# A change to a kernel

A Trainium2 kernel in raw Bass for eight cores. Each change is traced through the code before it is run; then its result is given, and at the end why.

## The inputs

From the reference program:

~~~python
kernel_name = 'mk_xattn_seq_d2_seqx_r4_f3e587'
~~~

The reference program's inputs, by name, type and shape, before any split over the cores:

~~~text
x: float32 [16, 128, 512]
ctx_2048: float32 [16, 128, 512]
mask_1x1xSxS2_fc1: float32 [1, 1, 128, 128]
mask_Bx1xSxS2_ff1: float32 [16, 1, 128, 128]
mask_BxS2_bf1: bool [16, 128]
L0_xattn_ln1_s: float32 [512]
L0_xattn_ln1_b: float32 [512]
L0_xattn_w_qkv: float32 [512, 1536]
L0_xattn_b_qkv: float32 [1536]
L0_xattn_w_ao: float32 [512, 512]
L0_xattn_b_ao: float32 [512]
L0_xattn_ln2_s: float32 [512]
L0_xattn_ln2_b: float32 [512]
L0_xattn_w_q: float32 [512, 512]
L0_xattn_b_q: float32 [512]
L0_xattn_w_kv: float32 [512, 1024]
L0_xattn_b_kv: float32 [1024]
L0_xattn_w_co: float32 [512, 512]
L0_xattn_b_co: float32 [512]
L0_xattn_ln3_s: float32 [512]
L0_xattn_ln3_b: float32 [512]
L0_xattn_w1: float32 [512, 2048]
L0_xattn_b1: float32 [2048]
L0_xattn_w2: float32 [2048, 512]
L0_xattn_b2: float32 [512]
L1_xattn_ln1_w: float32 [512]
L1_xattn_ln1_b: float32 [512]
L1_xattn_q_w: float32 [512, 512]
L1_xattn_q_b: float32 [512]
L1_xattn_k_w: float32 [512, 512]
L1_xattn_k_b: float32 [512]
L1_xattn_v_w: float32 [512, 512]
L1_xattn_v_b: float32 [512]
L1_xattn_cproj_w: float32 [512, 512]
L1_xattn_cproj_b: float32 [512]
L1_xattn_ln2_w: float32 [512]
L1_xattn_ln2_b: float32 [512]
L1_xattn_fc_w: float32 [512, 2048]
L1_xattn_fc_b: float32 [2048]
L1_xattn_proj_w: float32 [2048, 512]
L1_xattn_proj_b: float32 [512]
~~~

## The kernel

This version passes the check below.

~~~python
from contextlib import ExitStack
import numpy as np
import concourse.bass as bass
from concourse import mybir
F32 = mybir.dt.float32
F32R = mybir.dt.float32r
U8 = mybir.dt.uint8
ALU = mybir.AluOpType
ACT = mybir.ActivationFunctionType
P = 128
CORES = 8
BATCH, S, D = 16, 128, 512
NB = BATCH // CORES
TOK = NB * S
NH, HD = 16, 32
KC = D // P
HALF = KC // 2
HJ = P // HD
F = 2048
HC = F // P
TAIL = 4
TILES = NB * KC
EPS = 1e-5
SCALE = float(HD) ** -0.5
NEG = 10000.0
BIG = 3.4028234663852886e38
PACE = {("K", 0): 1, ("K", 1): 2, ("K", 2): 1, ("Q", 0): 1, ("S", 0): 1, ("O", 1): 2, ("Z", 4): 1,
        "V": 2, "H": 2, "F": 1, "G": 2}
EARLY = 4
STAGES = 6
SLOTS = 16
LEAD, LATE_LEAD = 11, 13
LOAD_LAG = 2
KEY_LAG = 1
FIRST_OUT = 4
FIRST_SUM = 5
TURN_LAG = 4
EXP_LAG = 1
SUM_LAG = 2
ALTERNATE = 30
PROBS = 6
S_BANKS, T_BANKS, P_BANKS = 3, 3, 2
QK_RING, H_RING, H_TMP, ROWS_RING, PT_RING = 4, 6, 4, 3, 2
def scores_and_context(a, fillers):
    steps = []
    for i in range(2, TILES + TURN_LAG):
        steps += fillers.get(i, []) + ([("S", a, i)] if i < TILES else [])
        t = i - TURN_LAG
        steps += ([("T", a, t)] if t >= 0 else []) + ([("A", a, t - 1)] if t >= 1 else [])
        steps += [("O", a, 0)] if t == FIRST_OUT else []
    return steps + fillers.get("context", []) + [("A", a, TILES - 1), ("O", a, 1)] + fillers.get("norm", [])
def norm_turn(l):
    return [("Z", l, b) for b in range(NB)]
def mlp(m):
    steps = [("H", m, 0), ("H", m, 1), ("H", m, 2)]
    for i in range(HC - TAIL):
        steps += [("F", m, i), ("H", m, i + 3)]
    return steps + [("H", m, HC - 1)] + [("G", m, b) for b in range(NB)]
SCHEDULE = (
    norm_turn(0) + [("K", 1, 0), ("K", 1, 1)]
    + [("K", 0, 0), ("Q", 0, 0), ("K", 0, 1), ("Q", 0, 1), ("K", 0, 2), ("K", 0, 3), ("S", 0, 0), ("Q", 0, 2),
       ("S", 0, 1), ("Q", 0, 3)]
    + scores_and_context(0, {3: [("V", 0, 0)], 4: [("V", 0, 1)], 6: [("K", 1, 2)], "context": [("K", 1, 3)],
                             "norm": [("V", 1, 0), ("Z", 1, 0), ("Z", 1, 1), ("V", 1, 1)]})
    + [("Q", 1, 0), ("Q", 1, 1), ("S", 1, 0), ("S", 1, 1), ("Q", 1, 2), ("Q", 1, 3)]
    + scores_and_context(1, {"norm": [("V", 2, 0), ("Z", 2, 0), ("Z", 2, 1), ("V", 2, 1)]})
    + mlp(0) + [("K", 2, 0), ("K", 2, 1)] + norm_turn(3) + [("K", 2, 2), ("K", 2, 3)]
    + [("Q", 2, 0), ("Q", 2, 1), ("S", 2, 0), ("S", 2, 1), ("Q", 2, 2), ("Q", 2, 3)]
    + scores_and_context(2, {"norm": [("Z", 4, 0), ("Z", 4, 1)]})
    + mlp(1))
AT = {step: n for n, step in enumerate(SCHEDULE)}
CHUNKS, FIRST_USE, LAST_USE = [], [], []
for _n, (_kind, _a, _i) in enumerate(SCHEDULE):
    _new = ([(_kind, _a, _i)] if _kind in "KQHF" else
            [(_kind, _a, _c) for _c in range(KC)] if _kind in "VO" and ("chunks", _kind, _a) not in AT else
            [("F", _a, HC - TAIL + _c) for _c in range(TAIL)] if _kind == "G" and _i == 0 else [])
    if _kind in "VO":
        AT[("chunks", _kind, _a)] = _n
    CHUNKS += _new
    FIRST_USE += [_n] * len(_new)
    LAST_USE += [AT[_kind, _a, NB - 1] if _kind in "VOG" else _n] * len(_new)
CHUNK = {name: n for n, name in enumerate(CHUNKS)}
def order(kinds):
    return [s for s in SCHEDULE if s[0] in kinds]
P_FILLS = []
for _s in SCHEDULE:
    if _s[0] in "KQVO":
        P_FILLS.append(_s)
    elif _s[0] == "F" and _s[2] == 0:
        P_FILLS += [("G", _s[1], _b) for _b in range(NB)]
S_FILLS = order("HS")
T_FILLS = []
for _s in SCHEDULE:
    if _s[0] == "T":
        T_FILLS.append(_s)
    elif _s[0] == "Z":
        T_FILLS += [(*_s, _half) for _half in range(2)]
QK = order("KQ")
VALUES = order("V")
SUMS = order("OG")
HIDDEN = order("H")
SHARES = order("F")
TILE = [("S", a, i) for a in range(3) for i in range(TILES)]
NORMS = [(l, b) for l in range(5) for b in range(NB)]
ROWS = [("V", 0), ("O", 0), ("V", 1), ("O", 1), ("V", 2), ("G", 0), ("O", 2), ("G", 1)]
ROW_LOADS = {("Z", 1, 0): [("O", 1)], ("Q", 1, 0): [("V", 2)], ("S", 1, 0): [("G", 0)], ("H", 0, 4): [("O", 2)],
             ("Q", 2, 0): [("G", 1)]}
BLOCKS = [("O", 0), ("O", 1), ("G", 0), ("O", 2), ("G", 1)]
VECTORS = [f"{n}{l}" for l in range(5) for n in ("ln_s", "ln_b")] + [f"bk{a}" for a in range(3)] \
    + [f"b1_{m}" for m in range(2)] + [f"bq{a}" for a in range(3)]
COL, N_COLS = {}, 0
for _v in VECTORS:
    COL[_v] = N_COLS
    N_COLS += HC if _v.startswith("b1_") else KC
def nth(order_of, name):
    return order_of.index(name) + 1
def lo_on_pool(n):
    return n % 2 == 1 if n < ALTERNATE else SCHEDULE[SPLIT_AT[n]][0] not in "HF"
def los(n, pool):
    return sum(lo_on_pool(k) == pool for k in range(n + 1))
def plan_splits():
    plan, done = {-1: range(EARLY)}, EARLY
    for s, (kind, a, i) in enumerate(SCHEDULE):
        pace = PACE.get(kind, PACE.get((kind, i if kind == "O" else a), 0))
        used = sum(f <= s for f in FIRST_USE)
        left = next((n for n, last in enumerate(LAST_USE) if last >= s), len(CHUNKS))
        needed = sum(f <= s + 2 for f in FIRST_USE)
        lead = LEAD if s < AT["O", 0, 1] else LATE_LEAD
        upto = min(len(CHUNKS), max(min(used + lead, left + SLOTS, done + pace), needed))
        plan[s] = range(done, max(done, upto))
        done = plan[s].stop
    return plan
SPLITS = plan_splits()
def due_splits(step):
    return SPLITS[step]
SPLIT_AT = {n: s for s in range(-1, len(SCHEDULE)) for n in due_splits(s)}
def due_loads(step):
    def target(s):
        lag = min(LOAD_LAG, s // 6)
        return min(len(CHUNKS), due_splits(s - lag).stop + STAGES) if s >= 0 else STAGES
    return range(target(step - 1) if step >= 0 else 0, target(step))
def softmax_at(step, lag):
    kind, a, i = step
    if kind == "S" and i >= lag:
        return [("S", a, i - lag)]
    if kind == "T" and i + TURN_LAG in range(TILES, TILES + lag):
        return [("S", a, i + TURN_LAG - lag)]
    return []
def build(nc, a, out):
    ctx = ExitStack()
    with ctx:
        def sb(name, shape, dt=F32):
            return ctx.enter_context(nc.sbuf_tensor(name, shape, dt))
        def psum(name):
            return ctx.enter_context(nc.psum_tensor(name, [P, 512], F32))
        def sem(name):
            return ctx.enter_context(nc.semaphore(name))
        w_stage = sb("w_stage", [P, STAGES, D])
        w_hi = sb("w_hi", [P, SLOTS, D], F32R)
        w_lo = sb("w_lo", [P, SLOTS, D], F32R)
        x = sb("x", [P, NB, D])
        z = sb("z", [P, NB, D])
        src_tmp = sb("src_tmp", [P, NB, KC, S])
        src_hi = sb("src_hi", [P, KC, TOK], F32R)
        src_lo = sb("src_lo", [P, KC, TOK], F32R)
        ctx_hi, ctx_lo = src_hi, src_lo
        enc_hi = sb("enc_hi", [P, KC, TOK], F32R)
        enc_lo = sb("enc_lo", [P, KC, TOK], F32R)
        qh_hi = sb("qh_hi", [P, H_RING, TOK], F32R)
        qh_lo = sb("qh_lo", [P, H_RING, TOK], F32R)
        qk_tmp = sb("qk_tmp", [P, QK_RING, TOK])
        k_dense = sb("k_dense", [P, 2, KC, 2, TOK], F32R)
        k_diag = sb("k_diag", [P, KC, 2, NB, HJ * S], F32R)
        v = sb("v", [P, 2, NB, D])
        probs = sb("probs", [P, PROBS, HJ * S])
        probsT = sb("probsT", [P, PT_RING, HJ * S])
        enc_raw = probs[:, 0:2, :].rearrange("p i (c t) -> p (i c) t", t=TOK)
        h_tmp = probs[:, 2:4, :].rearrange("p i (c t) -> p (i c) t", t=TOK)
        mask0 = sb("mask0", [P, S])
        mask0_add = sb("mask0_add", [P, S])
        mask1 = sb("mask1", [P, NB, S])
        mask1_add = sb("mask1_add", [P, NB, S])
        keys = sb("keys", [P, NB, S], U8)
        keys_add = sb("keys_add", [P, NB, S])
        cols = sb("cols", [P, N_COLS])
        rows = sb("rows", [P, ROWS_RING, D])
        ident = sb("ident", [P, P])
        bn = sb("bn", [P, NB, 6])
        stats = sb("stats", [P, NB, 2])
        var_eps = sb("var_eps", [P, NB])
        rstd = sb("rstd", [P, NB])
        minus_half = sb("minus_half", [P, 1])
        mn = sb("mn", [P, len(TILE), HJ])
        sums = sb("sums", [P, len(TILE), HJ])
        rsum = sb("rsum", [P, len(TILE), HJ])
        s_banks = [psum(f"s_bank{i}") for i in range(S_BANKS)]
        t_banks = [psum(f"t_bank{i}") for i in range(T_BANKS)]
        p_banks = [psum(f"p_bank{i}") for i in range(P_BANKS)]
        w_loaded = [sem(f"w_loaded{i}") for i in range(STAGES)]
        x_loaded = [sem(f"x_loaded{b}") for b in range(NB)]
        enc_loaded = sem("enc_loaded")
        cols_loaded = sem("cols_loaded")
        masks_loaded = sem("masks_loaded")
        rows_loaded = [sem(f"rows_loaded{i}") for i in range(ROWS_RING)]
        k_placed = [sem(f"k_placed{c}") for c in range(KC)]
        stored = sem("stored")
        ident_done = sem("ident_done")
        zeros_done = sem("zeros_done")
        cols_scaled = sem("cols_scaled")
        mask_terms = sem("mask_terms")
        w_hi_done = sem("w_hi_done")
        w_lo_dve = sem("w_lo_dve")
        w_lo_pool = sem("w_lo_pool")
        enc_hi_done = sem("enc_hi_done")
        enc_lo_done = sem("enc_lo_done")
        p_full = sem("p_full")
        s_full = sem("s_full")
        h_full = sem("h_full")
        f_used = sem("f_used")
        z_full = sem("z_full")
        t_full = sem("t_full")
        av_full = sem("av_full")
        ln_step = sem("ln_step")
        var_done = sem("var_done")
        rstd_done = sem("rstd_done")
        half_done = sem("half_done")
        z_done = sem("z_done")
        src_act = sem("src_act")
        src_dve = sem("src_dve")
        src_hi_done = sem("src_hi_done")
        src_lo_first = sem("src_lo_first")
        src_lo_last = sem("src_lo_last")
        qk_done = sem("qk_done")
        qk_hi_done = sem("qk_hi_done")
        qk_lo_done = sem("qk_lo_done")
        v_done = sem("v_done")
        masked = sem("masked")
        min_done = sem("min_done")
        exp_done = sem("exp_done")
        rsum_done = sem("rsum_done")
        pt_done = sem("pt_done")
        probs_done = sem("probs_done")
        ctx_hi_done = sem("ctx_hi_done")
        ctx_lo_done = sem("ctx_lo_done")
        res_biased = sem("res_biased")
        sum_done = sem("sum_done")
        h_done = sem("h_done")
        h_hi_done = sem("h_hi_done")
        h_lo_done = sem("h_lo_done")
        def p_bank(fill):
            return p_banks[P_FILLS.index(fill) % P_BANKS]
        def s_bank(fill):
            return s_banks[S_FILLS.index(fill) % S_BANKS]
        def t_bank(fill):
            return t_banks[T_FILLS.index(fill) % T_BANKS]
        def chunk_split(n):
            return (w_lo_pool, los(n, True)) if lo_on_pool(n) else (w_lo_dve, los(n, False))
        def chunk_used(n):
            kind, g, i = CHUNKS[n]
            if kind in "KQ":
                return p_full, nth(P_FILLS, (kind, g, i))
            if kind in "VO":
                return p_full, nth(P_FILLS, (kind, g, NB - 1))
            if kind == "H":
                return h_full, nth(HIDDEN, (kind, g, i))
            if i < HC - TAIL:
                return f_used, nth(SHARES, (kind, g, i))
            return p_full, nth(P_FILLS, ("G", g, NB - 1))
        def p_taken(fill):
            if fill[0] in "KQ":
                return qk_done, nth(QK, fill)
            if fill[0] == "V":
                return v_done, nth(VALUES, fill)
            return sum_done, nth(SUMS, fill)
        def s_taken(fill):
            if fill[0] == "H":
                return h_done, nth(HIDDEN, fill)
            return mask_read(TILE.index(fill))
        def mask_read(t):
            return (masked, t + 1) if t < 2 * TILES else (min_done, HJ * (t + 1))
        def t_taken(fill):
            if fill[0] == "Z":
                return src_taken(*fill[1:])
            return ctx_lo_done, TILES * fill[1] + fill[2] + 1
        def src_taken(l, b, half):
            if b == NB - 1 and half:
                return src_dve, l + 1
            return src_act, (2 * NB - 1) * l + 2 * b + half + 1
        def src_split(l, b):
            return (src_lo_last, l + 1) if b == NB - 1 else (src_lo_first, (NB - 1) * l + b + 1)
        def k_order(g, c):
            return nth(QK, ("K", g, c))
        def batch(b):
            return slice(b * S, (b + 1) * S)
        def block(c):
            return slice(c * P, (c + 1) * P)
        def row_loaded(key):
            k = ROWS.index(key)
            return rows_loaded[k % ROWS_RING], 16 * (k // ROWS_RING + 1)
        def row(key):
            return rows[:, ROWS.index(key) % ROWS_RING, :]
        blk = ctx.enter_context(nc.Block())
        @blk.sync
        def _(sp):
            def load_weights(step):
                for n in due_loads(step):
                    if n >= STAGES:
                        sp.wait_ge(*chunk_split(n - STAGES))
                    sp.dma_start(w_stage[:, n % STAGES, :], a["weights"][n]).then_inc(w_loaded[n % STAGES], 16)
            def load_row(key):
                k = ROWS.index(key)
                if k >= ROWS_RING:
                    old = ROWS[k - ROWS_RING]
                    if old[0] == "V":
                        sp.wait_ge(v_done, nth(VALUES, ("V", old[1], NB - 1)))
                    else:
                        sp.wait_ge(res_biased, NB * nth(BLOCKS, old))
                sp.dma_start(rows[:, k % ROWS_RING, :], a["rows"][k:k + 1, :].to_broadcast([P, D]))\
                    .then_inc(rows_loaded[k % ROWS_RING], 16)
            def place_keys(g, c):
                sp.wait_ge(qk_lo_done, k_order(g, c))
                if g:
                    sp.wait_ge(s_full, TILES * (g - 1) + KC * (NB - 1) + c + 1)
                else:
                    sp.wait_ge(zeros_done, 2)
                for j in range(HJ):
                    part = slice(j * HD, (j + 1) * HD)
                    sp.dma_start(k_diag[part, c, :, :, batch(j)].bitcast(F32),
                                 k_dense[part, g % 2, c, :, :].bitcast(F32).rearrange("p e (b k) -> p e b k", b=NB))\
                        .then_inc(k_placed[c], 16)
            for b in range(NB):
                sp.dma_start(x[:, b, :], a["x"][b]).then_inc(x_loaded[b], 16)
            sp.dma_start(w_stage[:, 0, :], a["weights"][0]).then_inc(w_loaded[0], 16)
            sp.dma_start(enc_raw, a["enc"]).then_inc(enc_loaded, 16)
            sp.dma_start(cols[:], a["cols"]).then_inc(cols_loaded, 16)
            for n in due_loads(-1)[1:]:
                sp.dma_start(w_stage[:, n, :], a["weights"][n]).then_inc(w_loaded[n], 16)
            for key in ROWS[:ROWS_RING]:
                load_row(key)
            key_due = {}
            for g in range(3):
                for c in range(KC):
                    at = max(AT["K", g, c], AT["S", g - 1, KC * (NB - 1) + c] if g else 0)
                    key_due.setdefault(at + KEY_LAG, []).append((g, c))
            for n, step in enumerate(SCHEDULE):
                for g, c in key_due.get(n, []):
                    place_keys(g, c)
                load_weights(n)
                if step == ("K", 1, 0):
                    sp.dma_start(mask0[:], a["mask0"]).then_inc(masks_loaded, 16)
                    sp.dma_start(mask1[:], a["mask1"]).then_inc(masks_loaded, 16)
                    sp.dma_start(keys[:], a["keys"].rearrange("(o b) k -> o b k", o=1).to_broadcast([P, NB, S]))\
                        .then_inc(masks_loaded, 16)
                for key in ROW_LOADS.get(step, []):
                    load_row(key)
            for b in range(NB):
                sp.wait_ge(sum_done, len(SUMS) - NB + b + 1)
                sp.dma_start(out[b], x[:, b, :]).then_inc(stored, 16)
            sp.wait_ge(stored, 16 * NB)
        @blk.tensor
        def _(pe):
            def await_bank(fills, banks, taken, fill):
                n = fills.index(fill)
                if n >= banks:
                    pe.wait_ge(*taken(fills[n - banks]))
            def await_all(signals):
                for signal in signals:
                    pe.wait_ge(*signal)
            def columns(dst, n, hi, lo, lo_ready):
                pe.wait_ge(*chunk_split(n))
                w = n % SLOTS
                for c in range(KC):
                    nc.tensor.matmul(dst, w_hi[:, w, block(c)], hi[:, c, :], start=(c == 0), stop=False)
                for c in range(KC):
                    nc.tensor.matmul(dst, w_lo[:, w, block(c)], hi[:, c, :], start=False, stop=False)
                await_all(lo_ready)
                for c in range(KC):
                    last = nc.tensor.matmul(dst, w_hi[:, w, block(c)], lo[:, c, :], start=False, stop=(c == KC - 1))
                return last
            def rows_product(dst, n, hi, lo, first, final):
                pe.wait_ge(*chunk_split(n))
                w = n % SLOTS
                nc.tensor.matmul(dst, hi, w_hi[:, w, :], start=first, stop=False)
                nc.tensor.matmul(dst, hi, w_lo[:, w, :], start=False, stop=False)
                return nc.tensor.matmul(dst, lo, w_hi[:, w, :], start=False, stop=final)
            def source_of(kind, g):
                if g and kind in "KV":
                    return enc_hi, enc_lo, [(enc_hi_done, KC)], [(enc_lo_done, KC)]
                l = g if kind != "H" else (2, 4)[g]
                l = 3 if kind != "H" and g == 2 else l
                return src_hi, src_lo, [(src_hi_done, NB * (l + 1))], [src_split(l, b) for b in range(NB)]
            def keys_queries(step):
                kind, g, c = step
                hi, lo, hi_ready, lo_ready = source_of(kind, g)
                await_all(hi_ready)
                await_bank(P_FILLS, P_BANKS, p_taken, step)
                columns(p_bank(step)[:, 0:TOK], CHUNK[step], hi, lo, lo_ready).then_inc(p_full, 1)
            def values(step):
                kind, g, b = step
                hi, lo, _, lo_ready = source_of(kind, g)
                await_all(lo_ready)
                await_bank(P_FILLS, P_BANKS, p_taken, step)
                for c in range(KC):
                    last = rows_product(p_bank(step)[:], CHUNK["V", g, c], hi[:, c, batch(b)], lo[:, c, batch(b)],
                                        c == 0, c == KC - 1)
                last.then_inc(p_full, 1)
            def scores(step):
                _, g, i = step
                b, c = divmod(i, KC)
                pe.wait_ge(qk_lo_done, nth(QK, ("Q", g, c)))
                pe.wait_ge(k_placed[c], 16 * HJ * (g + 1))
                await_bank(S_FILLS, S_BANKS, s_taken, step)
                dst = s_bank(step)
                nc.tensor.matmul(dst[:], qh_hi[:, c, batch(b)], k_diag[:, c, 0, b, :], start=True, stop=False)
                nc.tensor.matmul(dst[:], qh_lo[:, c, batch(b)], k_diag[:, c, 0, b, :], start=False, stop=False)
                nc.tensor.matmul(dst[:], qh_hi[:, c, batch(b)], k_diag[:, c, 1, b, :], start=False, stop=True)\
                    .then_inc(s_full, 1)
            def turn(step):
                _, g, i = step
                t = TILES * g + i
                pe.wait_ge(probs_done, t + 1)
                await_bank(T_FILLS, T_BANKS, t_taken, step)
                for j in range(HJ):
                    last = nc.tensor.transpose(t_bank(step)[:, batch(j)], probs[:, t % PROBS, batch(j)], ident[:])
                last.then_inc(t_full, 1)
            def contexts(step):
                _, g, i = step
                b, c = divmod(i, KC)
                t = TILES * g + i
                pe.wait_ge(v_done, nth(VALUES, ("V", g, b)))
                pe.wait_ge(pt_done, t + 1)
                dst = t_bank(("T", g, i))
                for j in range(HJ):
                    h = HJ * c + j
                    last = nc.tensor.matmul(dst[j * HD:(j + 1) * HD, 0:S], v[:, g % 2, b, h * HD:(h + 1) * HD],
                                            probsT[:, t % PT_RING, batch(j)], start=True, stop=True)
                last.then_inc(av_full, 1)
            def project(step):
                _, g, b = step
                await_bank(P_FILLS, P_BANKS, p_taken, step)
                for c in range(KC):
                    pe.wait_ge(ctx_lo_done, TILES * g + KC * b + c + 1)
                    last = rows_product(p_bank(step)[:], CHUNK["O", g, c], ctx_hi[:, c, batch(b)],
                                        ctx_lo[:, c, batch(b)], c == 0, c == KC - 1)
                last.then_inc(p_full, 1)
            def norm(step):
                _, l, b = step
                pe.wait_ge(z_done, nth(NORMS, (l, b)))
                for half in range(2):
                    await_bank(T_FILLS, T_BANKS, t_taken, (*step, half))
                    for c in range(HALF):
                        last = nc.tensor.transpose(t_bank((*step, half))[:, block(c)], z[:, b, block(HALF * half + c)],
                                                   ident[:])
                    last.then_inc(z_full, 1)
            def hidden(step):
                _, m, i = step
                hi, lo, hi_ready, lo_ready = source_of("H", m)
                await_all(hi_ready)
                await_bank(S_FILLS, S_BANKS, s_taken, step)
                columns(s_bank(step)[:, 0:TOK], CHUNK[step], hi, lo, lo_ready).then_inc(h_full, 1)
            def share(m, i, b):
                r = i % H_RING
                pe.wait_ge(h_lo_done, nth(HIDDEN, ("H", m, i)))
                return rows_product(p_bank(("G", m, b))[:], CHUNK["F", m, i], qh_hi[:, r, batch(b)],
                                    qh_lo[:, r, batch(b)], i == 0, i == HC - 1)
            def shares(step):
                _, m, i = step
                for b in range(NB):
                    if i == 0:
                        await_bank(P_FILLS, P_BANKS, p_taken, ("G", m, b))
                    last = share(m, i, b)
                last.then_inc(f_used, 1)
            def last_shares(step):
                _, m, b = step
                for i in range(HC - TAIL, HC):
                    last = share(m, i, b)
                last.then_inc(p_full, 1)
            pe.wait_ge(ident_done, 2)
            doing = {"K": keys_queries, "Q": keys_queries, "V": values, "S": scores, "T": turn, "A": contexts,
                     "O": project, "Z": norm, "H": hidden, "F": shares, "G": last_shares}
            for step in SCHEDULE:
                doing[step[0]](step)
        @blk.scalar
        def _(act):
            def round_weights(step):
                for n in due_splits(step):
                    act.wait_ge(w_loaded[n % STAGES], 16 * (n // STAGES + 1))
                    if n >= SLOTS:
                        act.wait_ge(*chunk_used(n - SLOTS))
                    nc.scalar.activation(w_hi[:, n % SLOTS, :], w_stage[:, n % STAGES, :], ACT.Copy)\
                        .then_inc(w_hi_done, 1)
            def keys_queries(step):
                kind, g, c = step
                n = QK.index(step)
                act.wait_ge(p_full, nth(P_FILLS, step))
                if n >= QK_RING:
                    act.wait_ge(qk_lo_done, n - QK_RING + 1)
                at = COL[f"b{kind.lower()}{g}"] + c
                nc.scalar.activation(qk_tmp[:, n % QK_RING, :], p_bank(step)[:, 0:TOK], ACT.Identity,
                                     bias=cols[:, at:at + 1], scale=(-SCALE if kind == "Q" else 1.0))\
                    .then_inc(qk_done, 1)
            def exps(step):
                _, g, i = step
                t = TILES * g + i
                for j in range(HJ):
                    act.wait_ge(min_done, HJ * t + j + 1)
                    part = probs[:, t % PROBS, batch(j)]
                    e = nc.scalar.activation(part, part, ACT.Exp, bias=mn[:, t, j:j + 1], scale=-1.0,
                                             accum_out=sums[:, t, j:j + 1])
                e.then_inc(exp_done, 1)
            def turned(step):
                _, g, i = step
                t = TILES * g + i
                act.wait_ge(t_full, t + 1)
                if t >= PT_RING:
                    act.wait_ge(av_full, t - PT_RING + 1)
                nc.scalar.activation(probsT[:, t % PT_RING, :], t_bank(step)[:], ACT.Copy).then_inc(pt_done, 1)
            def norm(step):
                _, l, b = step
                if l:
                    act.wait_ge(*src_split(l - 1, b))
                for half in range(2 if b < NB - 1 else 1):
                    act.wait_ge(z_full, 2 * NORMS.index((l, b)) + half + 1)
                    for c in range(HALF * half, HALF * (half + 1)):
                        s, o = COL[f"ln_s{l}"] + c, COL[f"ln_b{l}"] + c
                        last = nc.scalar.activation(src_tmp[:, b, c, :], t_bank((*step, half))[:, block(c % HALF)],
                                                    ACT.Identity, bias=cols[:, o:o + 1], scale=cols[:, s:s + 1])
                    last.then_inc(src_act, 1)
            def hidden(step):
                _, m, i = step
                n = HIDDEN.index(step)
                act.wait_ge(h_full, n + 1)
                if n >= H_TMP:
                    act.wait_ge(h_lo_done, n - H_TMP + 1)
                at = COL[f"b1_{m}"] + i
                nc.scalar.activation(h_tmp[:, n % H_TMP, :], s_bank(step)[:, 0:TOK], ACT.Gelu_apprx_tanh,
                                     bias=cols[:, at:at + 1]).then_inc(h_done, 1)
            act.wait_ge(enc_loaded, 16)
            for c in range(KC):
                nc.scalar.activation(enc_hi[:, c, :], enc_raw[:, c, :], ACT.Copy).then_inc(enc_hi_done, 1)
            round_weights(-1)
            act.wait_ge(cols_scaled, 1)
            doing = {"K": keys_queries, "Q": keys_queries, "T": turned, "Z": norm, "H": hidden}
            for n, step in enumerate(SCHEDULE):
                for tile in softmax_at(step, EXP_LAG):
                    exps(tile)
                if step[0] in doing:
                    doing[step[0]](step)
                round_weights(n)
        @blk.vector
        def _(dve):
            ln_steps = 2
            normed = set()
            def statistics(l, batches):
                done = ln_steps * NORMS.index((l, batches[0]))
                for b in batches:
                    if l:
                        dve.wait_ge(sum_done, nth(SUMS, (*BLOCKS[l - 1], b)))
                    else:
                        dve.wait_ge(x_loaded[b], 16)
                    nc.vector.bn_stats(bn[:, b, :], x[:, b, :]).then_inc(ln_step, 1)
                done += len(batches)
                for n, b in enumerate(batches):
                    dve.wait_ge(ln_step, done - len(batches) + n + 1)
                    nc.vector.bn_aggr(stats[:, b, :], bn[:, b, :]).then_inc(ln_step, 1)
                done += len(batches)
                for n, b in enumerate(batches):
                    dve.wait_ge(ln_step, done - len(batches) + n + 1)
                    nc.vector.tensor_scalar(var_eps[:, b:b + 1], stats[:, b, 1:2], EPS, None, ALU.add)\
                        .then_inc(var_done, 1)
            def normalised(l, b):
                dve.wait_ge(rstd_done, nth(NORMS, (l, b)))
                if l:
                    dve.wait_ge(z_full, 2 * nth(NORMS, (l - 1, b)))
                nc.vector.tensor_scalar(z[:, b, :], x[:, b, :], stats[:, b, 0:1], rstd[:, b:b + 1], ALU.subtract,
                                        ALU.mult).then_inc(z_done, 1)
            def split_weights(step):
                for n in due_splits(step):
                    if not lo_on_pool(n):
                        dve.wait_ge(w_hi_done, n + 1)
                        nc.vector.tensor_tensor(w_lo[:, n % SLOTS, :], w_stage[:, n % STAGES, :],
                                                w_hi[:, n % SLOTS, :].bitcast(F32), ALU.subtract).then_inc(w_lo_dve, 1)
            def keys_queries(step):
                kind, g, c = step
                n = QK.index(step)
                dve.wait_ge(qk_done, n + 1)
                hi, lo = (qh_hi[:, c, :], qh_lo[:, c, :]) if kind == "Q" else (k_dense[:, g % 2, c, 0, :],
                                                                              k_dense[:, g % 2, c, 1, :])
                nc.vector.tensor_copy(hi, qk_tmp[:, n % QK_RING, :]).then_inc(qk_hi_done, 1)
                dve.wait_ge(qk_hi_done, n + 1)
                nc.vector.tensor_tensor(lo, qk_tmp[:, n % QK_RING, :], hi.bitcast(F32), ALU.subtract)\
                    .then_inc(qk_lo_done, 1)
            def values(step):
                _, g, b = step
                dve.wait_ge(p_full, nth(P_FILLS, step))
                dve.wait_ge(*row_loaded(("V", g)))
                nc.vector.tensor_tensor(v[:, g % 2, b, :], p_bank(step)[:], row(("V", g)), ALU.add).then_inc(v_done, 1)
            def masked_scores(step):
                _, g, i = step
                b = i // KC
                t = TILES * g + i
                tile = probs[:, t % PROBS, :]
                src = s_bank(step)
                add = (mask0_add[:], mask1_add[:, b, :], keys_add[:, b, :])[g]
                dve.wait_ge(s_full, t + 1)
                if t >= PROBS:
                    dve.wait_ge(t_full, t - PROBS + 1)
                if g < 2:
                    mult = (mask0[:], mask1[:, b, :])[g]
                    nc.vector.tensor_tensor(
                        tile.rearrange("p (j k) -> p j k", j=HJ), src[:].rearrange("p (j k) -> p j k", j=HJ),
                        mult.unsqueeze(1).to_broadcast([P, HJ, S]), ALU.mult).then_inc(masked, 1)
                    dve.wait_ge(masked, t + 1)
                for j in range(HJ):
                    nc.vector.tensor_tensor_reduce(
                        out=tile[:, batch(j)], in0=(tile if g < 2 else src)[:, batch(j)], in1=add, scale=1.0,
                        scalar=BIG, op0=ALU.add, op1=ALU.min, accum_out=mn[:, t, j:j + 1]).then_inc(min_done, 1)
            def reciprocals(step):
                _, g, i = step
                t = TILES * g + i
                dve.wait_ge(exp_done, t + 1)
                nc.vector.reciprocal(rsum[:, t, :], sums[:, t, :]).then_inc(rsum_done, 1)
            def contexts(step):
                _, g, i = step
                b, c = divmod(i, KC)
                bank = t_bank(("T", g, i))
                dve.wait_ge(av_full, TILES * g + i + 1)
                nc.vector.tensor_copy(ctx_hi[:, c, batch(b)], bank[:, 0:S]).then_inc(ctx_hi_done, 1)
                dve.wait_ge(ctx_hi_done, TILES * g + i + 1)
                nc.vector.tensor_tensor(ctx_lo[:, c, batch(b)], bank[:, 0:S], ctx_hi[:, c, batch(b)].bitcast(F32),
                                        ALU.subtract).then_inc(ctx_lo_done, 1)
            def residual(step):
                kind, g, b = step
                dve.wait_ge(p_full, nth(P_FILLS, step))
                l = BLOCKS.index((kind, g))
                dve.wait_ge(res_biased, NB * l + b + 1)
                nc.vector.tensor_tensor(x[:, b, :], p_bank(step)[:], x[:, b, :], ALU.add).then_inc(sum_done, 1)
                if l + 1 < len(BLOCKS):
                    statistics(l + 1, [b])
            def next_norm(step):
                kind, g, b = step
                l = BLOCKS.index((kind, g)) + 1
                if l < len(BLOCKS):
                    if b == NB - 1 and AT["Z", l, 0] == AT[step] + 1:
                        norm(("Z", l, 0))
                        normed.add(("Z", l, 0))
                    normalised(l, b)
            def norm(step):
                if step in normed:
                    return
                _, l, b = step
                if b == NB - 1:
                    dve.wait_ge(z_full, 2 * nth(NORMS, (l, b)))
                    if l:
                        dve.wait_ge(*src_split(l - 1, b))
                    for c in range(HALF, KC):
                        s, o = COL[f"ln_s{l}"] + c, COL[f"ln_b{l}"] + c
                        last = nc.vector.tensor_scalar(src_tmp[:, b, c, :], t_bank((*step, 1))[:, block(c % HALF)],
                                                       cols[:, s:s + 1], cols[:, o:o + 1], ALU.mult, ALU.add)
                    last.then_inc(src_dve, 1)
                for half in range(2):
                    dve.wait_ge(*src_taken(l, b, half))
                nc.vector.tensor_copy(src_hi[:, :, batch(b)], src_tmp[:, b, :, :]).then_inc(src_hi_done, 1)
                if b == NB - 1:
                    dve.wait_ge(src_hi_done, nth(NORMS, (l, b)))
                    nc.vector.tensor_tensor(src_lo[:, :, batch(b)], src_tmp[:, b, :, :],
                                            src_hi[:, :, batch(b)].bitcast(F32), ALU.subtract).then_inc(src_lo_last, 1)
            def hidden(step):
                _, m, i = step
                n = HIDDEN.index(step)
                dve.wait_ge(h_done, n + 1)
                if i >= H_RING:
                    dve.wait_ge(f_used, nth(SHARES, ("F", m, i - H_RING)))
                nc.vector.tensor_copy(qh_hi[:, i % H_RING, :], h_tmp[:, n % H_TMP, :]).then_inc(h_hi_done, 1)
                dve.wait_ge(h_hi_done, n + 1)
                nc.vector.tensor_tensor(qh_lo[:, i % H_RING, :], h_tmp[:, n % H_TMP, :],
                                        qh_hi[:, i % H_RING, :].bitcast(F32), ALU.subtract).then_inc(h_lo_done, 1)
            nc.vector.memset(k_diag[:, 0, :, :, :].bitcast(F32), 0.0).then_inc(zeros_done, 1)
            statistics(0, range(NB))
            for c in range(KC):
                dve.wait_ge(enc_hi_done, c + 1)
                nc.vector.tensor_tensor(enc_lo[:, c, :], enc_raw[:, c, :], enc_hi[:, c, :].bitcast(F32),
                                        ALU.subtract).then_inc(enc_lo_done, 1)
                if c == 0:
                    for b in range(NB):
                        normalised(0, b)
            dve.wait_ge(cols_loaded, 16)
            q_cols = cols[:, COL["bq0"]:N_COLS]
            nc.vector.tensor_scalar(q_cols, q_cols, -SCALE, None, ALU.mult).then_inc(cols_scaled, 1)
            split_weights(-1)
            doing = {"K": keys_queries, "Q": keys_queries, "V": values, "S": masked_scores, "A": contexts,
                     "O": residual, "G": residual, "Z": norm, "H": hidden}
            for n, step in enumerate(SCHEDULE):
                if step == ("S", 0, 0):
                    dve.wait_ge(masks_loaded, 48)
                    for dst, src, by in ((mask0_add, mask0, NEG), (mask1_add, mask1, NEG), (keys_add, keys, BIG)):
                        nc.vector.tensor_scalar(dst[:], src[:], -by, by, ALU.mult, ALU.add).then_inc(mask_terms, 1)
                    dve.wait_ge(mask_terms, 3)
                if step[0] in doing and not (step[0] == "O" and step[2] == 0):
                    doing[step[0]](step)
                if step[0] == "G" or step[0] == "O" and step[2]:
                    next_norm(step)
                if step[0] == "A" and step[2] == FIRST_SUM:
                    residual(("O", step[1], 0))
                if step[0] == "A" and step[2] == TILES - 1:
                    next_norm(("O", step[1], 0))
                for tile in softmax_at(step, SUM_LAG):
                    reciprocals(tile)
                if n:
                    split_weights(n - 1)
        @blk.gpsimd
        def _(pool):
            def split_weights(step):
                for n in due_splits(step):
                    if lo_on_pool(n):
                        pool.wait_ge(w_hi_done, n + 1)
                        nc.gpsimd.tensor_tensor(w_lo[:, n % SLOTS, :], w_stage[:, n % STAGES, :],
                                                w_hi[:, n % SLOTS, :].bitcast(F32), ALU.subtract)\
                            .then_inc(w_lo_pool, 1)
            def normalise(step):
                _, g, i = step
                t = TILES * g + i
                pool.wait_ge(rsum_done, t + 1)
                tile = probs[:, t % PROBS, :].rearrange("p (j k) -> p j k", j=HJ)
                nc.gpsimd.tensor_tensor(tile, tile, rsum[:, t, :].unsqueeze(2).to_broadcast([P, HJ, S]),
                                        ALU.mult).then_inc(probs_done, 1)
            def norm(step):
                _, l, b = step
                if b < NB - 1:
                    pool.wait_ge(src_hi_done, nth(NORMS, (l, b)))
                    nc.gpsimd.tensor_tensor(src_lo[:, :, batch(b)], src_tmp[:, b, :, :],
                                            src_hi[:, :, batch(b)].bitcast(F32), ALU.subtract).then_inc(src_lo_first, 1)
            def root(l, b):
                pool.wait_ge(var_done, nth(NORMS, (l, b)))
                nc.gpsimd.tensor_tensor(rstd[:, b:b + 1], var_eps[:, b:b + 1], minus_half[:], ALU.pow)\
                    .then_inc(rstd_done, 1)
            def add_bias(l, b):
                pool.wait_ge(z_done, nth(NORMS, (l, b)))
                pool.wait_ge(*row_loaded(BLOCKS[l]))
                nc.gpsimd.tensor_tensor(x[:, b, :], x[:, b, :], row(BLOCKS[l]), ALU.add).then_inc(res_biased, 1)
            nc.gpsimd.memset(minus_half[:], -0.5).then_inc(half_done, 1)
            nc.gpsimd.memset(ident[:], 0.0).then_inc(ident_done, 1)
            pool.wait_ge(ident_done, 1)
            nc.gpsimd.affine_select(out=ident[:], in_=ident[:], compare_op=ALU.not_equal, fill=1.0, base=0,
                                    pattern=[[-1, P]], channel_multiplier=1).then_inc(ident_done, 1)
            for c in range(1, KC):
                last = nc.gpsimd.memset(k_diag[:, c, :, :, :].bitcast(F32), 0.0)
                if c == KC - 2:
                    pool.wait_ge(half_done, 1)
                    for b in range(NB):
                        root(0, b)
            last.then_inc(zeros_done, 1)
            split_weights(-1)
            biased_at = {("Q", 0, 3): 0, ("Q", 1, 1): 1, ("H", 0, 2): 2, ("Q", 2, 1): 3, ("H", 1, 2): 4}
            for n, step in enumerate(SCHEDULE):
                if step[0] == "Z":
                    norm(step)
                for tile in softmax_at(step, SUM_LAG):
                    normalise(tile)
                if n:
                    split_weights(n - 1)
                if step[0] == "A" and step[2] == FIRST_SUM:
                    root(BLOCKS.index(("O", step[1])) + 1, 0)
                if step[0] == "O" and step[2] or step[0] == "G" and step[1] == 0:
                    root(BLOCKS.index((step[0], step[1])) + 1, step[2])
                if step in biased_at:
                    for b in range(NB):
                        add_bias(biased_at[step], b)
L0, L1 = "L0_xattn_", "L1_xattn_"
COLUMN_WEIGHTS = {("Q", 0): (L0 + "w_qkv", 0), ("K", 0): (L0 + "w_qkv", D), ("Q", 1): (L0 + "w_q", 0),
                  ("K", 1): (L0 + "w_kv", 0), ("Q", 2): (L1 + "q_w", 0), ("K", 2): (L1 + "k_w", 0),
                  ("H", 0): (L0 + "w1", 0), ("H", 1): (L1 + "fc_w", 0)}
ROW_WEIGHTS = {("V", 0): (L0 + "w_qkv", 2 * D), ("O", 0): (L0 + "w_ao", 0), ("V", 1): (L0 + "w_kv", D),
               ("O", 1): (L0 + "w_co", 0), ("V", 2): (L1 + "v_w", 0), ("O", 2): (L1 + "cproj_w", 0),
               ("F", 0): (L0 + "w2", 0), ("F", 1): (L1 + "proj_w", 0)}
ROW_BIASES = {("V", 0): (L0 + "b_qkv", 2 * D), ("O", 0): (L0 + "b_ao", 0), ("V", 1): (L0 + "b_kv", D),
              ("O", 1): (L0 + "b_co", 0), ("V", 2): (L1 + "v_b", 0), ("G", 0): (L0 + "b2", 0),
              ("O", 2): (L1 + "cproj_b", 0), ("G", 1): (L1 + "proj_b", 0)}
COLUMN_VECTORS = {
    "ln_s0": (L0 + "ln1_s", 0), "ln_b0": (L0 + "ln1_b", 0), "ln_s1": (L0 + "ln2_s", 0), "ln_b1": (L0 + "ln2_b", 0),
    "ln_s2": (L0 + "ln3_s", 0), "ln_b2": (L0 + "ln3_b", 0), "ln_s3": (L1 + "ln1_w", 0), "ln_b3": (L1 + "ln1_b", 0),
    "ln_s4": (L1 + "ln2_w", 0), "ln_b4": (L1 + "ln2_b", 0), "bk0": (L0 + "b_qkv", D), "bk1": (L0 + "b_kv", 0),
    "bk2": (L1 + "k_b", 0), "b1_0": (L0 + "b1", 0), "b1_1": (L1 + "fc_b", 0), "bq0": (L0 + "b_qkv", 0),
    "bq1": (L0 + "b_q", 0), "bq2": (L1 + "q_b", 0)}
def lay_out_weights(inputs):
    parts = []
    for kind, g, i in CHUNKS:
        if (kind, g) in COLUMN_WEIGHTS:
            name, at = COLUMN_WEIGHTS[kind, g]
            w = inputs[name][:, at + i * P:at + (i + 1) * P]
            parts.append(w.reshape(KC, P, P).transpose(1, 0, 2).reshape(P, D))
        else:
            name, at = ROW_WEIGHTS[kind, g]
            parts.append(inputs[name][i * P:(i + 1) * P, at:at + D])
    return np.ascontiguousarray(np.stack(parts))
def lay_out_columns(inputs):
    parts = []
    for key in VECTORS:
        name, at = COLUMN_VECTORS[key]
        n = P * (HC if key.startswith("b1_") else KC)
        parts.append(inputs[name][at:at + n].reshape(-1, P).T)
    return np.ascontiguousarray(np.concatenate(parts, axis=1))
def kernel(**inputs):
    import concourse.bacc as _bacc
    from concourse.bass_utils import run_bass_kernel_spmd as _run
    inputs = {k: np.asarray(val) for k, val in inputs.items()}
    shared = {
        "weights": lay_out_weights(inputs),
        "cols": lay_out_columns(inputs),
        "rows": np.ascontiguousarray(np.stack([inputs[ROW_BIASES[k][0]][ROW_BIASES[k][1]:ROW_BIASES[k][1] + D]
                                               for k in ROWS])),
        "mask0": np.ascontiguousarray(inputs["mask_1x1xSxS2_fc1"][0, 0]),
    }
    cores = []
    for c in range(CORES):
        mine = slice(c * NB, (c + 1) * NB)
        cores.append(dict(
            shared,
            x=np.ascontiguousarray(inputs["x"][mine]),
            enc=np.ascontiguousarray(inputs["ctx_2048"][mine].reshape(TOK, KC, P).transpose(2, 1, 0)),
            mask1=np.ascontiguousarray(inputs["mask_Bx1xSxS2_ff1"][mine, 0].transpose(1, 0, 2)),
            keys=np.ascontiguousarray(inputs["mask_BxS2_bf1"][mine]).view(np.uint8)))
    nc = _bacc.Bacc("TRN2", target_bir_lowering=False, num_devices=CORES)
    args = {name: nc.dram_tensor(f"in_{name}", arr.shape, mybir.dt.from_np(arr.dtype), kind="ExternalInput").ap()
            for name, arr in cores[0].items()}
    out = nc.dram_tensor("out_0", (NB, S, D), F32, kind="ExternalOutput").ap()
    build(nc, args, out)
    r = _run(nc, [{f"in_{name}": arr for name, arr in core.items()} for core in cores], core_ids=list(range(CORES)))
    return np.concatenate([r.results[c]["out_0"] for c in range(CORES)], axis=0)
~~~

## The check

Each version is built for the chip and then run in the instruction-level simulator with its race detector on. The run must end, and the outputs must be finite and agree with the reference within bounds. A version can fail by a data race, a semaphore race, a deadlock, NaN or inf, wrong values, a read of memory that it has not written, or a refusal by the build. The simulator fills memory that was never written with NaN and refuses most reads of bytes that still belong to an earlier tile.

## Change 1, to the kernel above

~~~diff
--- before.py
+++ after.py
@@ -102,12 +102,12 @@
 SHARES = order("F")
 TILE = [("S", a, i) for a in range(3) for i in range(TILES)]
 NORMS = [(l, b) for l in range(5) for b in range(NB)]
-ROWS = [("V", 0), ("O", 0), ("V", 1), ("O", 1), ("V", 2), ("G", 0), ("O", 2), ("G", 1)]
-ROW_LOADS = {("Z", 1, 0): [("O", 1)], ("Q", 1, 0): [("V", 2)], ("S", 1, 0): [("G", 0)], ("H", 0, 4): [("O", 2)],
+ROWS = [("O", 0), ("O", 1), ("G", 0), ("O", 2), ("G", 1)]
+ROW_LOADS = {("V", 0, 0): [("O", 0)], ("Z", 1, 0): [("O", 1)], ("S", 1, 0): [("G", 0)], ("H", 0, 4): [("O", 2)],
              ("Q", 2, 0): [("G", 1)]}
 BLOCKS = [("O", 0), ("O", 1), ("G", 0), ("O", 2), ("G", 1)]
 VECTORS = [f"{n}{l}" for l in range(5) for n in ("ln_s", "ln_b")] + [f"bk{a}" for a in range(3)] \
-    + [f"b1_{m}" for m in range(2)] + [f"bq{a}" for a in range(3)]
+    + [f"bv{a}" for a in range(3)] + [f"b1_{m}" for m in range(2)] + [f"bq{a}" for a in range(3)]
 COL, N_COLS = {}, 0
 for _v in VECTORS:
     COL[_v] = N_COLS
@@ -311,10 +311,7 @@
                 k = ROWS.index(key)
                 if k >= ROWS_RING:
                     old = ROWS[k - ROWS_RING]
-                    if old[0] == "V":
-                        sp.wait_ge(v_done, nth(VALUES, ("V", old[1], NB - 1)))
-                    else:
-                        sp.wait_ge(res_biased, NB * nth(BLOCKS, old))
+                    sp.wait_ge(res_biased, NB * nth(BLOCKS, old))
                 sp.dma_start(rows[:, k % ROWS_RING, :], a["rows"][k:k + 1, :].to_broadcast([P, D]))\
                     .then_inc(rows_loaded[k % ROWS_RING], 16)
             def place_keys(g, c):
@@ -335,8 +332,6 @@
             sp.dma_start(cols[:], a["cols"]).then_inc(cols_loaded, 16)
             for n in due_loads(-1)[1:]:
                 sp.dma_start(w_stage[:, n, :], a["weights"][n]).then_inc(w_loaded[n], 16)
-            for key in ROWS[:ROWS_RING]:
-                load_row(key)
             key_due = {}
             for g in range(3):
                 for c in range(KC):
@@ -499,6 +494,10 @@
                 nc.scalar.activation(qk_tmp[:, n % QK_RING, :], p_bank(step)[:, 0:TOK], ACT.Identity,
                                      bias=cols[:, at:at + 1], scale=(-SCALE if kind == "Q" else 1.0))\
                     .then_inc(qk_done, 1)
+            def values(step):
+                _, g, b = step
+                act.wait_ge(p_full, nth(P_FILLS, step))
+                nc.scalar.activation(v[:, g % 2, b, :], p_bank(step)[:], ACT.Copy).then_inc(v_done, 1)
             def exps(step):
                 _, g, i = step
                 t = TILES * g + i
@@ -540,7 +539,7 @@
                 nc.scalar.activation(enc_hi[:, c, :], enc_raw[:, c, :], ACT.Copy).then_inc(enc_hi_done, 1)
             round_weights(-1)
             act.wait_ge(cols_scaled, 1)
-            doing = {"K": keys_queries, "Q": keys_queries, "T": turned, "Z": norm, "H": hidden}
+            doing = {"K": keys_queries, "Q": keys_queries, "V": values, "T": turned, "Z": norm, "H": hidden}
             for n, step in enumerate(SCHEDULE):
                 for tile in softmax_at(step, EXP_LAG):
                     exps(tile)
@@ -590,11 +589,6 @@
                 dve.wait_ge(qk_hi_done, n + 1)
                 nc.vector.tensor_tensor(lo, qk_tmp[:, n % QK_RING, :], hi.bitcast(F32), ALU.subtract)\
                     .then_inc(qk_lo_done, 1)
-            def values(step):
-                _, g, b = step
-                dve.wait_ge(p_full, nth(P_FILLS, step))
-                dve.wait_ge(*row_loaded(("V", g)))
-                nc.vector.tensor_tensor(v[:, g % 2, b, :], p_bank(step)[:], row(("V", g)), ALU.add).then_inc(v_done, 1)
             def masked_scores(step):
                 _, g, i = step
                 b = i // KC
@@ -625,10 +619,13 @@
                 b, c = divmod(i, KC)
                 bank = t_bank(("T", g, i))
                 dve.wait_ge(av_full, TILES * g + i + 1)
-                nc.vector.tensor_copy(ctx_hi[:, c, batch(b)], bank[:, 0:S]).then_inc(ctx_hi_done, 1)
+                bias = cols[:, COL[f"bv{g}"] + c:COL[f"bv{g}"] + c + 1]
+                nc.vector.tensor_scalar(ctx_hi[:, c, batch(b)], bank[:, 0:S], bias, None, ALU.add)\
+                    .then_inc(ctx_hi_done, 1)
                 dve.wait_ge(ctx_hi_done, TILES * g + i + 1)
-                nc.vector.tensor_tensor(ctx_lo[:, c, batch(b)], bank[:, 0:S], ctx_hi[:, c, batch(b)].bitcast(F32),
-                                        ALU.subtract).then_inc(ctx_lo_done, 1)
+                nc.vector.scalar_tensor_tensor(ctx_lo[:, c, batch(b)], bank[:, 0:S], bias,
+                                               ctx_hi[:, c, batch(b)].bitcast(F32), ALU.add, ALU.subtract)\
+                    .then_inc(ctx_lo_done, 1)
             def residual(step):
                 kind, g, b = step
                 dve.wait_ge(p_full, nth(P_FILLS, step))
@@ -688,7 +685,7 @@
             q_cols = cols[:, COL["bq0"]:N_COLS]
             nc.vector.tensor_scalar(q_cols, q_cols, -SCALE, None, ALU.mult).then_inc(cols_scaled, 1)
             split_weights(-1)
-            doing = {"K": keys_queries, "Q": keys_queries, "V": values, "S": masked_scores, "A": contexts,
+            doing = {"K": keys_queries, "Q": keys_queries, "S": masked_scores, "A": contexts,
                      "O": residual, "G": residual, "Z": norm, "H": hidden}
             for n, step in enumerate(SCHEDULE):
                 if step == ("S", 0, 0):
@@ -773,14 +770,13 @@
 ROW_WEIGHTS = {("V", 0): (L0 + "w_qkv", 2 * D), ("O", 0): (L0 + "w_ao", 0), ("V", 1): (L0 + "w_kv", D),
                ("O", 1): (L0 + "w_co", 0), ("V", 2): (L1 + "v_w", 0), ("O", 2): (L1 + "cproj_w", 0),
                ("F", 0): (L0 + "w2", 0), ("F", 1): (L1 + "proj_w", 0)}
-ROW_BIASES = {("V", 0): (L0 + "b_qkv", 2 * D), ("O", 0): (L0 + "b_ao", 0), ("V", 1): (L0 + "b_kv", D),
-              ("O", 1): (L0 + "b_co", 0), ("V", 2): (L1 + "v_b", 0), ("G", 0): (L0 + "b2", 0),
+ROW_BIASES = {("O", 0): (L0 + "b_ao", 0), ("O", 1): (L0 + "b_co", 0), ("G", 0): (L0 + "b2", 0),
               ("O", 2): (L1 + "cproj_b", 0), ("G", 1): (L1 + "proj_b", 0)}
 COLUMN_VECTORS = {
     "ln_s0": (L0 + "ln1_s", 0), "ln_b0": (L0 + "ln1_b", 0), "ln_s1": (L0 + "ln2_s", 0), "ln_b1": (L0 + "ln2_b", 0),
     "ln_s2": (L0 + "ln3_s", 0), "ln_b2": (L0 + "ln3_b", 0), "ln_s3": (L1 + "ln1_w", 0), "ln_b3": (L1 + "ln1_b", 0),
     "ln_s4": (L1 + "ln2_w", 0), "ln_b4": (L1 + "ln2_b", 0), "bk0": (L0 + "b_qkv", D), "bk1": (L0 + "b_kv", 0),
-    "bk2": (L1 + "k_b", 0), "b1_0": (L0 + "b1", 0), "b1_1": (L1 + "fc_b", 0), "bq0": (L0 + "b_qkv", 0),
+    "bk2": (L1 + "k_b", 0), "bv0": (L0 + "b_qkv", 2 * D), "bv1": (L0 + "b_kv", D), "bv2": (L1 + "v_b", 0), "b1_0": (L0 + "b1", 0), "b1_1": (L1 + "fc_b", 0), "bq0": (L0 + "b_qkv", 0),
     "bq1": (L0 + "b_q", 0), "bq2": (L1 + "q_b", 0)}
 def lay_out_weights(inputs):
     parts = []
~~~

### Trace

**Step 1. The diff, hunk by hunk.**
- `ROWS` shrinks from 8 to 5 entries. The `("V", g)` rows go, and `ROW_LOADS` gains `("V", 0, 0): [("O", 0)]`. `VECTORS` gains `bv0..2`, so `cols` grows by 12 fp32 columns.
- `load_row` loses its `v_done` branch and keeps the `res_biased` wait.
- The SP prologue loses `for key in ROWS[:ROWS_RING]: load_row(key)`.
- ACT gains `values`: `p_bank` to `v`, incrementing `v_done`. Its dispatch gains "V".
- DVE loses `values`, with its `p_full` and `row_loaded` waits, and the dispatch entry.
- DVE `contexts` adds the bias: `tensor_scalar` for hi, `scalar_tensor_tensor` for lo.
- The host tables drop the V row biases and add the `bv` columns.

**Step 2. Is the bias algebra right?** `v` now lacks its bias. The probabilities are multiplied by `rsum` before the transpose, so each row sums to 1 up to rounding, and P(V+b) = PV + b. The context bank holds head dimensions on partitions (`dst[j * HD:(j + 1) * HD, 0:S]`), with chunk c covering features 128c..128c+127. `COL[f"bv{g}"] + c` is that same block in the layout of `lay_out_columns`. The offsets 2*D, D and 0 match the old row biases. The values agree.

**Step 3. Does `q_cols` still scale only the query biases?** `cols[:, COL["bq0"]:N_COLS]` starts after `bv` and `b1_`, because the new names are inserted before `b1_0`. The scale therefore leaves `bv` alone. DVE waits on `cols_loaded` before any `contexts`, so the columns are written before the read. The growth is 48 bytes per partition, minor.

**Step 4. Are the new operands legal?** `scalar_tensor_tensor` takes `bank` (PSUM), the pointer `bias` (SBUF) and `ctx_hi` (SBUF). That is one PSUM tensor input, within the one-per-instruction limit of the Trainium skill's page "PSUM — Partial Sum Buffer", and every operand starts at partition 0. The `ctx_hi_done` wait stands between the hi write and the lo read. ACT reading a PSUM bank into SBUF is allowed.

**Step 5. Can ACT overwrite `v` too early?** For V(2,b), ACT writes `v[:, 0, b, :]`, last read by the g=0 context matmuls. ACT waits `p_full` for V(2,b), raised by a PE matmul issued after all of those. Matmuls complete in program order, so `act.wait_ge(p_full, nth(P_FILLS, step))` closes this. All `v_done` increments come from ACT in `VALUES` order, so the counts used by `contexts` and `p_taken` remain valid.

**Step 6. Who loads row ("O", 0), and when?** With the prologue loop gone, the only load is in SP's schedule loop at step ("V", 0, 0). The consumer is Pool's `add_bias(0, b)`, where `biased_at = {("Q", 0, 3): 0, ...}`. Schedule positions, counted out:
- Z00=0, Z01=1, K10=2, K11=3, K00=4, Q00=5, K01=6, Q01=7, K02=8, K03=9.
- S00=10, Q02=11, S01=12, Q03=13, S02=14, V00=15.

Pool needs the row at its step 13, while SP issues it at step 15. This alone is harmless if SP can reach 15 without help from Pool beyond step 13. Question: does SP wait on Pool work later than that?

**Step 7. The split plan by hand.** `done` starts at 4.
- s=0 and 1: pace 0, empty. s=2 (K,1; pace 2): {4,5}. s=3: {6,7}.
- From s=4, K,0 / Q,0 / S,0 all have pace 1. s=4: {8}, 5: {9}, 6: {10}, 7: {11}, 8: {12}, 9: {13}, 10: {14}, 11: {15}, 12: {16}, 13: {17}.
- The caps do not bind. At s=13 `used` = 10, so `used + lead` = 21; `left` = 9, so 25; `done + pace` = 18. `due_splits(13)` is {17}, with stop 18.

`lo_on_pool(17)` is true (odd and below 30). `los(17, True)` counts 1, 3, ..., 17, which is 9.

**Step 8. SP's loads up to step 15.** For s in 12..15, `lag = min(2, s // 6)` = 2.
- target(12) = due_splits(10).stop + 6 = 21.
- target(13) = 16 + 6 = 22.
- target(14) = 17 + 6 = 23.
- target(15) = 18 + 6 = 24.

So `due_loads(15)` = {23}. Since 23 >= STAGES, SP executes `sp.wait_ge(*chunk_split(17))`, which is `w_lo_pool >= 9`. In the loop `load_weights(n)` stands before `for key in ROW_LOADS.get(step, []): load_row(key)`. SP must pass that wait before it issues the row DMA.

**Step 9. Pool around step 13.** Pool runs `split_weights(n - 1)`. At step 12 it takes `due_splits(11)` = {15}, bringing `w_lo_pool` to 8. At step 13 it takes `due_splits(12)` = {16}, which is even and belongs to DVE, so the count stays 8. Then `step in biased_at` is true and Pool runs `add_bias(0, 0)`: the `z_done` wait passes, then `pool.wait_ge(*row_loaded(BLOCKS[l]))` asks `rows_loaded[0] >= 16`. Chunk 17 is split only at Pool's step 14, behind this wait.

Pool therefore waits for the row DMA, SP waits for `w_lo_pool` = 9 before issuing it, and the ninth increment lies behind Pool's wait in its own stream. Nobody else increments `w_lo_pool` or `rows_loaded[0]`. `key` 0 uses slot 0, and the next user of that slot, ("O", 2), comes far later on SP. The cycle closes on every timing.

**Step 10. Could an off-by-one dissolve the cycle?** A row issued while SP is at step 14 or earlier would need only chunk_split(16), a DVE chunk. At step 15 the index is 17, Pool's. The `ROW_LOADS` key is ("V", 0, 0), filler of i=3, placed after S02 and before S03, so position 15 holds. The old code loaded the row before the loop and had no such dependency.

**Step 11. The remaining places.** ("O", 1) loads at Z10 and ("G", 0) at S10, into fresh ring slots; their waits come after the stall. ACT's `values` at V00 waits on PE, which raises no race before this. PE continues for some steps on loaded chunks, then starves once Pool's normalisation never comes.

**Step 12. Weighing.** Numerics, operand rules and the `v` and `p_bank` orderings hold. The moved row load forms a certain two-engine cycle between SP and Pool, independent of timing and met before any output is stored. The forecast is a deadlock.

Verdict before the run: it deadlocks (chance of passing: 3 in 100).

### Result

The version deadlocked.

~~~text
DeadlockException: Deadlock detected!
simulate(): machine quiescent with 18 timeline(s) still parked — deadlock:
  core 0 I-124: parked on SemWait { wait: SyncWait { sync_type: semaphore, id: 125, ant_name: Some("w_lo_pool"), wait_mode: sem_ge_imm, wait_value: Some(9), wait_reg: None }, receive_overhead_ns: 0 }
  core 0 I-2487: parked on SemWait { wait: SyncWait { sync_type: semaphore, id: 105, ant_name: Some("w_loaded5"), wait_mode: sem_ge_imm, wait_value: Some(64), wait_reg: None }, receive_overhead_ns: 4 }
  core 0 I-3328: parked on SemWait { wait: SyncWait { sync_type: semaphore, id: 123, ant_name: Some("w_hi_done"), wait_mode: sem_ge_imm, wait_value: Some(25), wait_reg: None }, receive_overhead_ns: 7 }
  core 0 I-4114: parked on SemWait { wait: SyncWait { sync_type: semaphore, id: 111, ant_name: Some("rows_loaded0"), wait_mode: sem_ge_imm, wait_value: Some(16), wait_reg: None }, receive_overhead_ns: 35 }
[cut]
~~~

## Trying a fix

Step 9 found this cycle: SP's I-124 awaits `w_lo_pool` 9, Pool's I-4114 awaits `rows_loaded0` 16. The row needs issuing before SP depends on Pool past step 13. Key `("K", 1, 0)`, step 2, keeps the smaller tables; the other four row loads precede their consumers safely.

~~~diff
--- before.py
+++ after.py
@@ -104,5 +104,5 @@
 NORMS = [(l, b) for l in range(5) for b in range(NB)]
 ROWS = [("O", 0), ("O", 1), ("G", 0), ("O", 2), ("G", 1)]
-ROW_LOADS = {("V", 0, 0): [("O", 0)], ("Z", 1, 0): [("O", 1)], ("S", 1, 0): [("G", 0)], ("H", 0, 4): [("O", 2)],
+ROW_LOADS = {("K", 1, 0): [("O", 0)], ("Z", 1, 0): [("O", 1)], ("S", 1, 0): [("G", 0)], ("H", 0, 4): [("O", 2)],
              ("Q", 2, 0): [("G", 1)]}
 BLOCKS = [("O", 0), ("O", 1), ("G", 0), ("O", 2), ("G", 1)]
~~~

At step 2 SP's last load is chunk 11, which needs `w_lo_pool` 3 from chunk 5; Pool splits that at its step 3, ahead of `add_bias(0, 0)`. Later, slot 0 is reloaded after `res_biased` 2 and slot 1 after 4. Space and counts stay unchanged. The remaining risk is a fault hidden by the stall, in ACT's `values` or the biased context split, but their orderings and values check out. Chance of passing: 92 in 100.

The patched version passed the check.

The run confirms that the stall is gone and that no fault hid behind it in this check; the patched version was not run on a chip. The patch cures the fault by moving one issue point, with no added wait. Of the change it gives up only the place of the row ("O", 0) load at ("V", 0, 0); the load stays in SP's schedule loop, at step 2. The bias move passed as a whole, and no run tested its hunks alone. The other row loads need no mending.

## Why change 1 failed

The deciding rule comes from the code: each engine's stream meets its waits in program order, so a load must not stand behind a wait for work that its consumer does only after using it. Before the change `for key in ROWS[:ROWS_RING]: load_row(key)`, ahead of SP's schedule loop, protected the row. A chip would be harmed too, because the same semaphore waits are unsatisfiable there (not run).

The trace in hindsight. The forecast was right, and by the real cause. Steps 6 to 9 decided it, and the recount agrees with them. Step 10 rightly ruled out an off-by-one. The patched version keeps the bias move, ACT's `values` and the `scalar_tensor_tensor`, so the check accepted what steps 2 to 5 had found sound. What the chip does with them is not run.

To carry over. When a load moves from a prologue into a scheduled loop, list the waits its issuing engine meets before it. Then check that none needs an increment which comes only after the consumer's wait for that load, whether the consumer makes it or another engine that depends on the consumer.
